# A change to a kernel

A Trainium2 kernel in raw Bass. Each change is traced through the code before it is run; then its result is given, and at the end why.

## The inputs

From the reference program:

~~~python
kernel_name = 'mk_seq_postln_d1_jaxref_r4_309a5f'
~~~

The reference program's inputs, by name, type and shape:

~~~text
L0_attn_x: float32 [8, 512, 256]
L0_attn_in_proj_w: float32 [512, 256]
L0_attn_in_proj_b: float32 [512]
L0_attn_conv_w: float32 [256, 1, 4]
L0_attn_conv_b: float32 [256]
L0_attn_bc_w: float32 [32, 256]
L0_attn_bc_b: float32 [32]
L0_attn_dt_w: float32 [256, 256]
L0_attn_dt_b: float32 [256]
L0_attn_A_log: float32 [256, 16]
L0_attn_D: float32 [256]
L0_attn_out_w: float32 [256, 256]
L0_attn_out_b: float32 [256]
L0_attn_ln_g: float32 [256]
L0_attn_ln_b: float32 [256]
L0_ffn_router_weight: float32 [8, 256]
L0_ffn_router_bias: float32 [8]
L0_ffn_gate_up_proj: float32 [8, 1024, 256]
L0_ffn_gate_up_proj_bias: float32 [8, 1024]
L0_ffn_down_proj: float32 [8, 256, 512]
L0_ffn_down_proj_bias: float32 [8, 256]
~~~

## The kernel

This version passes the check below. Parts that the changes do not touch are left out, as marked.

~~~python
from contextlib import ExitStack
import numpy as np
import concourse.bass as bass
from concourse import mybir
F32 = mybir.dt.float32
F32R = mybir.dt.float32r
BF16 = mybir.dt.bfloat16
U32 = mybir.dt.uint32
I32 = mybir.dt.int32
ALU = mybir.AluOpType
ACT = mybir.ActivationFunctionType
AX = mybir.AxisListType
P = 128
SEQS, LEN, D = 8, 512, 256
TOKENS = SEQS * LEN
STATE, TAPS = 16, 4
HALVES = D // P
CHPG = P // STATE
GROUPS = D // CHPG
SLOTS = STATE
TT = LEN // P
EPS = 1e-5
E, TOPK, INNER = 8, 4, 512
ALPHA, LIMIT = 1.702, 7.0
TOP = ALPHA * LIMIT / (1.0 + float(np.exp(-ALPHA * LIMIT)))
TILE = 512
SUBS = TILE // P
# ... lines 28 to 30 left out
CH = INNER // P
KD = D // P
W_GU, W_D, W_B = KD * 2 * INNER, CH * D, 2 * CH + D
W_ALL = W_GU + W_D + W_B
class Seq:
    def __init__(self, half, off):
        self.off, self.half = off, half
        self.n = 2 * half + off
        self.p = off % 2
        self.use = half + off // 2
    def at(self, d):
        return Seq(self.half, self.off + d)
class Round:
    FIRST, LAST = -1, SEQS + 1
    LOOP = range(3, SEQS - 1)
    def __init__(self, seq, like):
        self.s, self.like = seq, like
        self.a = like + 1 < SEQS
        self.b = 0 <= like < SEQS
        self.c = 0 <= like - 1 < SEQS
        self.d = 0 <= like - 2 < SEQS
        self.next_b = 0 <= like + 1 < SEQS
        self.e = 0 <= like - 3 < SEQS - 1
        self.last = like == Round.LAST
# ... lines 55 to 66 stand in the diff
        yield Round(Seq(0, i), i)
    with eng.Fori(lo // 2, hi // 2) as half:
        for off in range(2):
            yield Round(Seq(half, lo % 2 + off), lo + off)
    for i in range(hi, Round.LAST + 1):
        yield Round(Seq(0, i), i)
def constants():
    p = np.arange(P)
# ... lines 75 to 80 stand in the diff
    e = np.arange(E)
    c["lower"] = np.broadcast_to(e[None, :] < e[:, None], (P, E, E))
    c["upper"] = np.broadcast_to(e[None, :] > e[:, None], (P, E, E))
    c["slot"] = np.broadcast_to(np.arange(TOPK)[:, None], (P, TOPK, E))
    c["queue"] = np.broadcast_to(e * QUEUE, (P, E))
    c["token"] = p[:, None] + P * np.arange(TT)[None, :]
    c["spill"] = TOKENS + SUBS * p[:, None] + np.arange(SUBS)[None, :]
    c["tile"] = np.broadcast_to(np.arange(PLANNED)[:, None], (P, PLANNED, E))
    return {k: np.ascontiguousarray(np.broadcast_to(v, v.shape), dtype=np.float32).reshape(P, -1) for k, v in c.items()}
TILES = TOKENS * TOPK // TILE + E
PLANNED = TILES + 2
CONSTANTS = constants()
class Steps:
    def __init__(self, eng, sem, use, per):
        self.eng, self.sem, self.base, self.per, self.k = eng, sem, use * per, per, 0
    def then(self, ins):
        self.k += 1
        ins.then_inc(self.sem, 1)
        self.eng.wait_ge(self.sem, self.base + self.k)
    def step(self, ins):
        self.k += 1
        k = self.k
        ins.then_inc(self.sem, 1)
        yield
        self.eng.wait_ge(self.sem, self.base + k)
def weave(*chains):
    chains = list(chains)
    while chains:
        for c in list(chains):
# ... lines 110 to 119 stand in the diff
def build(nc, ctx, ins, out):
    def sem(name):
        return ctx.enter_context(nc.semaphore(name))
    def sb(name, *shape, dt=F32, at=ctx):
        return at.enter_context(nc.sbuf_tensor(name, [P, *shape], dt))
    def part(tensor, at, *shape):
        n = int(np.prod(shape))
        letters = "abc"[:len(shape)]
        text = f"p ({' '.join(letters)}) -> p {' '.join(letters)}"
        return tensor[:, at:at + n].rearrange(text, **dict(zip(letters, shape)))
    def ps(name, cols, at=ctx):
        return at.enter_context(nc.psum_tensor(name, [P, cols], F32))
    queues = nc.dram_tensor("queues", [E * QUEUE + TILE, ROW], F32).ap()
    total = nc.dram_tensor("total", [TOKENS + TILE, D], F32).ap()
    bc_rows = nc.dram_tensor("bc_rows", [2, STATE, 2, LEN], F32).ap()
    GU = KD * 2 * INNER
    NWE = GU + CH * D
    total_rows = total[0:TOKENS, :].rearrange("(s t p) d -> s p t d", t=TT, p=P)
    out_rows = out.rearrange("s (t p) d -> s p t d", p=P)
    base = sb("base", E)
    small = sb("small", sum(int(np.prod(shape)) for _, *shape in SMALL))
    at, small_parts = 0, {}
# ... lines 142 to 149 stand in the diff
    row_i = sb("row_i", PLANNED, dt=I32)
    base_i = sb("base_i", E, dt=I32)
    pairs_i = sb("pairs_i", 1, dt=I32)
    first_raw = sb("first_raw", W_ALL)
    first_wh = sb("first_wh", NWE, dt=F32R)
    first_wl = sb("first_wl", NWE, dt=F32R)
    first_rows = sb("first_rows", SUBS, ROW)
    one = ctx.enter_context(ExitStack())
    IN, DT_, OUT, BC = 0, 2 * D, 3 * D, 4 * D
# ... lines 159 to 165 stand in the diff
    skip_w = sb("skip_w", HALVES, P, at=one)
    before = sb("before", P, dt=BF16, at=one)
    ones = sb("ones", P, dt=BF16, at=one)
    A = KD * LEN
    xt = part(first_raw, 0, KD, LEN)
    x = sb("x", TT, D, at=one)
    xpad = part(first_raw, 2 * A, HALVES, TAPS - 1 + LEN)
    xc = [sb(f"xc{i}", HALVES, LEN, at=one) for i in range(2)]
    sg = [sb(f"sg{i}", HALVES, LEN, at=one) for i in range(2)]
    relu = part(first_raw, A, HALVES, LEN)
    expo = sb("expo", HALVES, LEN, at=one)
    rest = sb("rest", HALVES, LEN, at=one)
# ... lines 178 to 184 stand in the diff
    read = sb("read", 4, 2, LEN, at=one)
    y = sb("y", HALVES, LEN, at=one)
    z = sb("z", TT, D, at=one)
    stats = sb("stats", 2, TT, 6, at=one)
# ... lines 189 to 192 left out
    x1t = sb("x1t", KD, LEN, at=one)
    logp = x1t
# ... lines 195 to 202 left out
    spot = sb("spot", TT, TOPK, E, at=one)
    spot_sum = sb("spot_sum", TT, TOPK, at=one)
    index = [sb(f"index{i}", TT * TOPK, dt=U32, at=one) for i in range(2)]
    pone = ctx.enter_context(ExitStack())
    p_bank = [ps(f"p_bank{i}", 512, at=pone) for i in range(2)]
# ... lines 208 to 214 stand in the diff
    bank_read = [sem(f"bank_read{i}") for i in range(2)]
    s_silu, s_exp, s_log, s_rest0, s_rest, s_sum, s_dt, s_u = (
        sem(n) for n in ("s_silu", "s_exp", "s_log", "s_rest0", "s_rest", "s_sum", "s_dt", "s_u"))
    s_put = [sem(f"s_put{i}") for i in range(2)]
    s_rep = [sem(f"s_rep{i}") for i in range(RING)]
    s_order, s_decay, s_bu, s_state, s_read, s_added = (
# ... lines 221 to 226 stand in the diff
    s_scat = [sem(f"s_scat{i}") for i in range(2)]
# ... lines 228 to 236 stand in the diff
    PAIRS = SLOTS // 2
    def arrived(eng, s, t):
        pair = t // 2
        eng.wait_ge(s_rep[pair % RING], 16 * (PAIRS // RING * s.n + pair // RING + 1))
    def of_state(t, which):
        return bc[t // 2 % RING][:, t % 2, which, :].unsqueeze(1).broadcast_to([P, 2, LEN])
    def flat(ap):
        return ap.rearrange("p a b -> p (a b)")
    def full(eng, r, name):
        bank, n = r.block(name)
        eng.wait_ge(bank_full[bank], n)
        return p_bank[bank], bank_read[bank]
# ... lines 249 to 255 left out
    s_rows = [sem(f"s_rows{i}") for i in range(2)]
    s_tr, s_tok, s_share = sem("s_tr"), sem("s_tok"), sem("s_share")
    s_ends = sem("s_ends")
    s_tload, s_plan, s_tables, s_pad = sem("s_tload"), sem("s_plan"), sem("s_tables"), sem("s_pad")
    s_w = [sem(f"s_w{i}") for i in range(2)]
    s_wh, s_wl, s_bias = sem("s_wh"), sem("s_wl"), sem("s_bias")
    s_gu, s_down = sem("s_gu"), sem("s_down")
    def make_padding(dve):
        dve.memset(pad[:, :, :], 0.0).then_inc(s_ends, 1)
        dve.wait_ge(s_ends, 1)
        dve.tensor_copy(pad[:, :, COL_TOKEN].bitcast(I32), c_spill[:, :]).then_inc(s_ends, 1)
    def plan(dve):
        dve.wait_ge(s_tload, 16)
        steps = Steps(dve, s_plan, 0, 15)
# ... lines 270 to 278 left out
        for i, edge in enumerate((upto, first)):
            last = dve.tensor_tensor(past[:, i, :, :], edge[:, :].unsqueeze(1).broadcast_to([P, PLANNED, E]),
# ... lines 281 to 299 left out
    def copy_weights(act, t, part):
        if part == 0:
            act.wait_ge(s_w[t.p], 16 * (t.use + 1))
# ... lines 303 to 305 left out
        at = slice(part * GU // 2, (part + 1) * GU // 2) if part < 2 else slice(GU, NWE)
        act.activation(wh[t.p][:, at], raw_w[t.p][:, at], ACT.Copy).then_inc(s_wh, 1)
    def rest_of_weights(dve, t, part):
# ... lines 309 to 313 left out
        at = slice(part * GU // 2, (part + 1) * GU // 2) if part < 2 else slice(GU, NWE)
        last = dve.tensor_tensor(wl[t.p][:, at], raw_w[t.p][:, at], wh[t.p][:, at].bitcast(F32), ALU.subtract)
        if part > 0:
            last.then_inc(s_wl, 1)
# ... lines 318 to 323 left out
    def load_rows(sp, t):
# ... lines 325 to 327 left out
        after(sp, s_tr, KD * (t.n - 1))
        sp.dma_start(xq[t.p][:, :, :], queues[bass.ds(row, TILE), :].rearrange("(p a) c -> p a c", a=SUBS))\
          .then_inc(s_rows[t.p], 16)
    def write_spare_rows(sp):
        sp.dma_start(queues[E * QUEUE:, :].rearrange("(p a) c -> p a c", a=SUBS), pad[:, :, :]).then_inc(s_pad, 16)
        sp.dma_start(total[TOKENS:, :].rearrange("(p a) d -> p a d", a=SUBS), pad[:, :, 0:D]).then_inc(s_pad, 16)
    def write_ends(sp, some):
        for e in some:
# ... lines 336 to 354 stand in the diff
            return p_bank[bank], bank_full[bank]
        def product(out, weight, rhs, stop=True):
            for k in range(KD):
                mm = pe.matmul(out, weight(k), rhs(k), start=(k == 0), stop=(k == KD - 1 and stop))
            return mm
        def columns(at, n):
            return lambda k: w[:, k, at:at + n]
        def project(r, m):
            bank, done = block(r, f"in{m}")
            if m == 0:
# ... lines 365 to 370 stand in the diff
                pe.wait_ge(bank_read[src], n)
            b, _ = r.block(f"cv{h}")
            for j in some:
                mm = pe.matmul(p_bank[b][:, :], taps[:, TAPS * h + j, :], xpad[:, h, j:j + LEN],
                               start=(j == 0), stop=(j == TAPS - 1))
            if TAPS - 1 in some:
# ... lines 377 to 383 stand in the diff
            n = SLOTS * s.n + t
            if t == 0:
                after(pe, s_y, s.n)
                for h in range(HALVES):
                    pe.matmul(p_y[h][:, :], skip_w[:, h, :], xc[s.p][:, h, :], start=True, stop=False)
            pe.wait_ge(s_read, n + 1)
            for h in range(HALVES):
                mm = pe.matmul(p_y[h][:, :], ident[:, :], read[:, t % 4, h, :], start=False, stop=(t == SLOTS - 1))
            mm.then_inc(s_added, 1)
        def project_out(r, b):
            bank, done = block(r, f"o{b}")
            s = r.s.at(-1)
            if b == 0:
                pe.wait_ge(s_y, s.n + 1)
            for i in range(2):
# ... lines 399 to 405 stand in the diff
            s = r.s.at(-2)
            pe.wait_ge(s_x1, s.n + 1)
            for t in range(TT):
                mm = pe.transpose(bank[:, t * P:(t + 1) * P], rows[s.p][:, t, k * P:(k + 1) * P], ident[:, :])
            mm.then_inc(done, 1)
        def route(r):
            bank, done = block(r, "rt")
            for k in range(KD):
                src, n = r.block(f"tr{k}")
                pe.wait_ge(bank_read[src], n)
            for t in range(TT):
                for k in range(KD):
                    mm = pe.matmul(bank[:, t * E:(t + 1) * E], x1t[:, k, t * P:(t + 1) * P], wr[:, k, :],
                                   start=(k == 0), stop=(k == KD - 1))
            mm.then_inc(done, 1)
        def count(r):
            bank, done = block(r, "cnt")
            pe.wait_ge(s_chosen, r.s.at(-2).n + 1)
            pe.matmul(bank[:, 0:(TT + 1) * E], before[:, :], flat(chosen[:, :, :]), start=True, stop=False,
                      skip_group_check=True)
            for t in range(TT):
                n = TT - t
                mm = pe.matmul(bank[:, (t + 1) * E:(TT + 1) * E], ones[:, :],
                               chosen[:, t:t + 1, :].broadcast_to([P, n, E]), start=False, stop=(t == TT - 1),
                               skip_group_check=True)
            mm.then_inc(done, 1)
        for r in rounds(pe):
            for t in range(SLOTS):
# ... lines 434 to 443 left out
                if r.a and t == 3:
                    convolve(r, 0, range(TAPS))
                if r.d and t == 3:
                    count(r)
                if r.a and t in (4, 5):
                    half = TAPS // 2 * (t - 4)
# ... lines 450 to 461 stand in the diff
                    if t == 2 and r.like == 0:
# ... lines 463 to 475 stand in the diff
            if m == 2:
                after(act, s_y, s.n - 1)
            to = xpad[:, m, TAPS - 1:TAPS - 1 + LEN] if m < 2 else sg[s.p][:, m - 2, :]
            act.activation(to, bank[:, :], ACT.Identity, bias=b_in[:, m:m + 1]).then_inc(done, 1)
        def store_conv(r, h):
            s = r.s.at(1)
            bank, done = full(act, r, f"cv{h}")
            after(act, s_added, SLOTS * (s.n - 2) + 1)
            act.activation(xc[s.p][:, h, :], bank[:, :], ACT.Identity, bias=b_conv[:, h:h + 1]).then_inc(done, 1)
        def silu(r):
            s = r.s.at(1)
            for name in ("cv0", "cv1"):
                bank, n = r.block(name)
                act.wait_ge(bank_read[bank], n)
            act.activation(flat(xc[s.p][:, :, :]), flat(xc[s.p][:, :, :]), ACT.Silu).then_inc(s_silu, 1)
        def silu_gate(r):
            s = r.s.at(1)
            for name in ("in2", "in3"):
                bank, n = r.block(name)
                act.wait_ge(bank_read[bank], n)
            act.activation(flat(sg[s.p][:, :, :]), flat(sg[s.p][:, :, :]), ACT.Silu).then_inc(s_silu, 1)
        def store_dt(r, h):
            bank, done = full(act, r, f"dt{h}")
            if h == 0 and r.b:
                act.wait_ge(s_dt, r.s.n + 1)
            act.activation(relu[:, h, :], bank[:, :], ACT.Relu, bias=b_dt[:, h:h + 1])
            act.activation(expo[:, h, :], bank[:, :], ACT.Abs, bias=b_dt[:, h:h + 1]).then_inc(done, 1)
        def softplus(r):
            s = r.s.at(1)
            bank, n = r.block("dt1")
# ... lines 506 to 520 stand in the diff
            if t == 0:
                act.wait_ge(s_dt, s.n + 1)
            for h in range(HALVES):
                act.activation(decay[t % 2][:, h, 1:LEN], dt[s.p][:, h, 1:LEN], ACT.Exp, scale=rate[:, h, t:t + 1])\
                   .then_inc(s_decay, 1)
        def load_x(r):
            s = r.s
            after(act, s_residual, s.n - 1)
            act.dma_start(x[:, :, :], ins["x"][bass.ds(s.n, 1), :, :].rearrange("s (t p) d -> (s p) t d", p=P))\
               .then_inc(s_x, 16)
        def start_total(r):
            s = r.s.at(-1)
            act.wait_ge(s_x1, s.n + 1)
            act.dma_start(total_rows[bass.ds(s.n, 1), :, :, :].rearrange("s p t d -> (s p) t d"),
                          rows[s.p][:, :, 0:D]).then_inc(s_total[s.p], 16)
        def apply_norm(s, which, to, done):
            act.wait_ge(s_rstd, 4 * s.n + 2 * which + 2)
            for t in range(TT):
                last = act.activation(to[:, t, 0:D], z[:, t, :], ACT.Identity, bias=neg_mean[:, which, t:t + 1],
                                      scale=rstd[:, which, t:t + 1])
            last.then_inc(done, 1)
# ... lines 542 to 545 left out
        def store_x1t(r, k):
            bank, done = full(act, r, f"tr{k}")
            act.wait_ge(s_sum, SEQS if not r.a else r.s.n + 1)
            act.activation(x1t[:, k, :], bank[:, :], ACT.Copy).then_inc(done, 1)
        def router_exp(r):
            s = r.s.at(-2)
            act.wait_ge(s_rexp, 2 * s.n + 1)
            act.activation(flat(ex[:, :, :]), flat(ex[:, :, :]), ACT.Exp).then_inc(s_rexp, 1)
        for r in rounds(act):
            for t in range(SLOTS):
# ... lines 556 to 568 left out
                if r.like == Round.FIRST and t == SLOTS - 1:
                    act.wait_ge(s_set_dve, SET_DVE)
                if r.next_b and t == SLOTS - 1:
                    decays(r.s.at(1), 0)
                if r.d and t == 0:
                    store_x1t(r, 0)
                    store_x1t(r, 1)
                if r.a and t == 2:
                    store_in(r, 0)
# ... lines 578 to 589 stand in the diff
                    load_x(r)
                if r.c and t == 14:
# ... lines 592 to 605 stand in the diff
        dve.tensor_copy(before[:, :], c_before)
        dve.tensor_copy(ones[:, :], ones_f)
        dve.memset(scrap[:, 2:3], 0.0).then_inc(s_left, 1)
        dve.memset(chosen[:, :, :], 0.0)
        for h in range(HALVES):
            dve.tensor_scalar(skip_w[:, h, :], ident[:, :], skip[:, h:h + 1], None, ALU.mult)
        for h in range(2):
            last = dve.memset(rows[h][:, :, :], 0.0)
# ... lines 614 to 637 stand in the diff
            dve.wait_ge(s_silu, 2 * s.n + 1)
            after(dve, s_bu, SLOTS * s.n)
            dve.tensor_tensor(p_u[:, :], flat(dt[s.p][:, :, :]), flat(xc[s.p][:, :, :]), ALU.mult).then_inc(s_u, 1)
        def weigh_inputs(r, t):
            s = r.s
# ... lines 643 to 646 left out
            dve.tensor_tensor(p_bu[:, :].rearrange("p (a b) -> p a b", a=2), p_u[:, :].rearrange("p (a b) -> p a b", a=2),
                              of_state(t, 0), ALU.mult).then_inc(s_bu, 1)
        def scan(s, t):
# ... lines 650 to 653 left out
            dve.tensor_tensor_scan(flat(state[t % 4][:, :, :]), flat(decay[t % 2][:, :, :]), p_bu[:, :],
                                   0.0, ALU.mult, ALU.add).then_inc(s_state, 1)
        def gate(r):
# ... lines 657 to 659 left out
            for h in range(HALVES):
                last = dve.tensor_tensor(y[:, h, :], p_y[h][:, :], sg[s.p][:, h, :], ALU.mult)
            last.then_inc(s_y, 1)
        def add_input(r, b):
# ... lines 664 to 670 stand in the diff
            for t in range(TT):
                last = dve.bn_stats(stats[:, which, t, :], z[:, t, :])
            last.then_inc(s_stats, 1)
        def moments(s, which):
            steps = Steps(dve, s_norm, 2 * s.n + which, NORM_STEPS)
            dve.wait_ge(s_stats, 2 * s.n + which + 1)
            dve.memset(scrap[:, 0:1], 0.0)
            for t in range(TT):
                last = dve.bn_aggr(mv[:, which, t, :], stats[:, which, t, :])
# ... lines 680 to 683 left out
        def first_statistics(r):
            s = r.s.at(-1)
            for b in range(2):
                bank, n = r.block(f"o{b}")
                dve.wait_ge(bank_read[bank], n)
            statistics(s, 0)
        def residual(r):
            s = r.s.at(-1)
            dve.wait_ge(s_scaled, s.n + 1)
            dve.tensor_tensor(flat(z[:, :, :]), flat(z[:, :, :]), flat(x[:, :, :]), ALU.add).then_inc(s_residual, 1)
            dve.wait_ge(s_residual, s.n + 1)
            statistics(s, 1)
        def rank_experts(r, steps):
            s = r.s.at(-2)
            bank, done = full(dve, r, "rt")
            dve.tensor_tensor(lg[:, :, :], bank[:, 0:TT * E].rearrange("p (t e) -> p t e", e=E),
                              b_router[:, :].unsqueeze(1).broadcast_to([P, TT, E]), ALU.add).then_inc(done, 1)
            b, n = r.block("rt")
            dve.wait_ge(bank_read[b], n)
# ... lines 703 to 711 left out
            dve.tensor_scalar(chosen[:, 0:TT, :], rank[:, :, :], float(TOPK), None, ALU.is_lt).then_inc(s_chosen, 1)
# ... lines 713 to 725 left out
        def take_counts(r, steps):
            bank, done = full(dve, r, "cnt")
            steps.then(dve.tensor_tensor(place[:, :, :], bank[:, 0:TT * E].rearrange("p (t e) -> p t e", e=E),
                                         base[:, :].unsqueeze(1).broadcast_to([P, TT, E]), ALU.add))
            dve.tensor_tensor(base[:, :], base[:, :], bank[:, TT * E:(TT + 1) * E], ALU.add).then_inc(done, 1)
# ... lines 731 to 737 left out
        for r in rounds(dve):
            for t in range(SLOTS):
# ... lines 740 to 754 left out
                if r.last and t == 4:
                    b, n = r.block("cnt")
                    dve.wait_ge(bank_read[b], n)
                    dve.tensor_copy(base_i[:, :], base[:, :]).then_inc(s_ends, 1)
                if r.d and t == 5:
                    weave(weigh_experts(r, route_steps), places(r, route_steps))
                    assert route_steps.k == ROUTE_STEPS
                    dve.tensor_copy(index[r.s.at(-2).p][:, :], flat(spot_sum[:, :, :])).then_inc(s_index, 1)
                if r.c and t in (7, 8):
                    add_input(r, t - 7)
# ... lines 765 to 773 stand in the diff
                if r.a and t == SLOTS - 1:
                    drive(r)
                if r.b:
                    scan(r.s, t)
    def pool_stage1(pool):
        pool.wait_ge(s_set_dve, SET_DVE)
        def read_state(s, t):
# ... lines 781 to 783 left out
            pool.tensor_tensor(read[:, t % 4, :, :], state[t % 4][:, :, :], of_state(t, 1), ALU.mult).then_inc(s_read, 1)
        def power(s, which):
# ... lines 786 to 788 left out
            pool.tensor_tensor(neg_mean[:, which, :], neg_mean[:, which, :], rstd[:, which, :], ALU.mult)\
                .then_inc(s_rstd, 1)
        def scale(r):
            s = r.s.at(-1)
            pool.wait_ge(s_normed1, s.n + 1)
# ... lines 794 to 801 stand in the diff
                after(pool, s_scrap, s.n)
                pool.tensor_tensor(scrap[:, 1:2], neg_half[:, 0:1], neg_half[:, 0:1], ALU.mult).then_inc(s_scrap, 1)
            for i in some:
                pool.indirect_dma_start(queues, bass.IndirectOffsetOnAxis(ap=index[s.p][:, i:i + 1], axis=0),
                                        rows[s.p][:, i // TOPK, :], None).then_inc(s_scat[s.p], 16)
        SCATTERS_BEFORE = {7: (1,), 10: (3, 4), 13: (5, 6)}
        SCATTERS_AFTER = {6: (0,), 8: (2,), 14: (7,), 15: (8,)}
        def release_rows(r):
            s = r.s.at(-3)
            pool.wait_ge(s_scat[s.p], 16 * TT * TOPK * (s.use + 1))
            pool.wait_ge(s_total[s.p], 16 * (s.use + 1))
            pool.wait_ge(s_left, s.n + 1)
            pool.tensor_tensor(scrap[:, 2:3], neg_half[:, 0:1], neg_half[:, 0:1], ALU.mult).then_inc(s_left, 1)
        for r in rounds(pool):
            for t in range(SLOTS):
# ... lines 817 to 821 left out
                    read_state(r.s, t - 1)
                if r.e and t < 7:
                    scatter(r.s.at(-3), range(t + 9, t + 10))
                if r.d and t in SCATTERS_AFTER:
# ... lines 826 to 834 stand in the diff
                    power(r.s.at(-1), 1)
            if r.last:
                scatter(r.s.at(-2), range(9, TT * TOPK))
    def sp_stage1(sp):
        def load_sequence(r):
            s = r.s.at(1)
            if r.like > Round.FIRST:
                bank, n = Round(r.s.at(-1), r.like - 1).block("in3")
                sp.wait_ge(bank_full[bank], n)
            sp.dma_start(xt[:, :, :], ins["x_t"][bass.ds(s.n, 1), :, :].rearrange("s (k p) l -> (s p) k l", p=P))\
              .then_inc(s_xt, 16)
# ... lines 846 to 858 stand in the diff
              .then_inc(s_rep[pair % RING], 16)
        for i in range(Round.FIRST, SEQS):
            r = Round(Seq(0, i), i)
# ... lines 862 to 867 stand in the diff
                if r.b:
                    replicate(r.s, pair)
            if r.a:
                put(r)
    with nc.Block() as block:
        @block.tensor
        def _(pe):
            pe_stage1(pe)
        @block.scalar
        def _(act):
# ... lines 878 to 880 left out
        @block.vector
        def _(dve):
            dve_stage1(dve)
            plan(dve)
            for i in range(2):
                rest_of_weights(dve, Seq(0, 0), i)
        @block.gpsimd
        def _(pool):
            pool_stage1(pool)
# ... lines 890 to 896 stand in the diff
            sp.wait_ge(s_ends, 3)
            write_ends(sp, range(E // 2))
            sp.wait_ge(s_tables, 1)
            load_weights(sp, Seq(0, 0))
            write_ends(sp, range(E // 2, E))
            for i in range(2):
                sp.wait_ge(s_total[i], 16 * (SEQS // 2))
                sp.wait_ge(s_scat[i], 16 * TT * TOPK * (SEQS // 2))
# ... lines 905 to 913 left out
    bias = [sb(f"bias{i}", 2, CH, at=two) for i in range(2)]
# ... lines 915 to 930 left out
    s_scrap2 = sem("s_scrap2")
    s_xh, s_xl = sem("s_xh"), sem("s_xl")
    s_up, s_clip, s_a, s_ah, s_al = (sem(n) for n in ("s_up", "s_clip", "s_a", "s_ah", "s_al"))
    s_o, s_scaled_o = sem("s_o"), sem("s_scaled_o")
    s_add = [sem(f"s_add{i}") for i in range(2)]
# ... lines 936 to 945 left out
    def pe_stage2(pe):
        last_p = last_pair(pe)
        def transpose_tile(t):
            pe.wait_ge(s_rows[t.p], 16 * (t.use + 1))
            after(pe, s_xl, KD * t.n)
            for k in range(KD):
                for a in range(SUBS):
                    mm = pe.transpose(p_x[k][:, a * P:(a + 1) * P], xq[t.p][:, a, k * P:(k + 1) * P], ident[:, :])
                mm.then_inc(s_tr, 1)
        def up_projection(t, i):
            n = CH * t.n + i
            if i == 0:
                pe.wait_ge(s_xl, KD * (t.n + 1))
                pe.wait_ge(s_wl, 2 * t.n + 1)
            after(pe, s_up, n - 1)
            for to, at in ((p_g[i % 2], i * P), (p_up[i % 2], INNER + i * P)):
                for k in range(KD):
                    c = k * 2 * INNER + at
                    for m, (w, v) in enumerate(((wh, xh), (wh, xl), (wl, xh))):
                        mm = pe.matmul(to[:, :], w[t.p][:, c:c + P], v[t.p][:, k, :],
                                       start=(k == 0 and m == 0), stop=(k == KD - 1 and m == 2))
            mm.then_inc(s_gu, 1)
        def down_projection(t, i):
# ... lines 969 to 975 left out
            for a in range(SUBS):
                to = p_o[a // 2][:, (a % 2) * D:(a % 2 + 1) * D]
                for m, (v, w) in enumerate(((ah, wh), (ah, wl), (al, wh))):
                    mm = pe.matmul(to, v[:, i, a * P:(a + 1) * P], w[t.p][:, c:c + D],
                                   start=(i == 0 and a % 2 == 0 and m == 0), stop=(i == CH - 1 and m == 2),
                                   skip_group_check=True)
            mm.then_inc(s_down, 1)
# ... lines 983 to 995 left out
    def act_stage2(act):
        last_p = last_pair(act)
        def copy_tile(t, k):
            act.wait_ge(s_tr, KD * t.n + k + 1)
            if k == 0:
                after(act, s_gu, CH * (t.n - 1))
            act.activation(xh[t.p][:, k, :], p_x[k][:, :], ACT.Copy).then_inc(s_xh, 1)
# ... lines 1003 to 1012 left out
        def copy_product(t, i):
# ... lines 1014 to 1016 left out
            act.activation(ah[:, i, :], a_v[i % 2][:, :], ACT.Copy).then_inc(s_ah, 1)
        def copy_share(t, expert):
            act.wait_ge(s_rows[t.p], 16 * (t.use + 1))
            act.activation(share[t.p][:, :], xq[t.p][:, :, bass.ds(expert + COL_WEIGHT, 1)].rearrange("p a b -> p (a b)"),
                           ACT.Copy).then_inc(s_share, 1)
        def weigh_output(t):
            act.wait_ge(s_share, t.n + 1)
            for a in range(SUBS):
                if a % 2 == 0:
                    act.wait_ge(s_o, 2 * t.n + a // 2 + 1)
                last = act.activation(o_v[t.p][:, a, :], o_v[t.p][:, a, :], ACT.Copy, scale=share[t.p][:, a:a + 1])
            last.then_inc(s_scaled_o, 1)
# ... lines 1029 to 1056 left out
    def dve_stage2(dve):
        last_p = last_pair(dve)
        def read_bias(t):
            dve.wait_ge(s_w[t.p], 16 * (t.use + 1))
# ... lines 1061 to 1063 left out
        def rest_of_tile(t, k):
            dve.wait_ge(s_xh, KD * t.n + k + 1)
# ... lines 1066 to 1071 left out
        def rest_of_product(t, i):
            n = CH * t.n + i
            dve.wait_ge(s_ah, n + 1)
            dve.tensor_tensor(al[:, i, :], a_v[i % 2][:, :], ah[:, i, :].bitcast(F32), ALU.subtract).then_inc(s_al, 1)
# ... lines 1076 to 1080 left out
        def copy_tokens(t):
            dve.wait_ge(s_rows[t.p], 16 * (t.use + 1))
            after(dve, s_add[t.p], ADDS * t.use)
            dve.tensor_copy(tok[t.p][:, :], xq[t.p][:, :, COL_TOKEN].bitcast(I32)).then_inc(s_tok, 1)
        def read_output(t):
            for b in range(2):
                if b == 0:
                    dve.wait_ge(s_down, CH * (t.n + 1))
                dve.scalar_tensor_tensor(o_v[t.p][:, 2 * b:2 * b + 2, :], p_o[b][:, :].rearrange("p (a d) -> p a d", d=D),
                                         1.0 / ALPHA, b_down[t.p][:, :].unsqueeze(1).broadcast_to([P, 2, D]),
                                         ALU.mult, ALU.add).then_inc(s_o, 1)
# ... lines 1092 to 1114 left out
    def pool_stage2(pool):
        last_p = last_pair(pool)
        def add_output(t):
            if t.off != 0 or not isinstance(t.half, int):
                last = t.at(-1)
                pool.wait_ge(s_add[last.p], ADDS * (last.use + 1))
# ... lines 1121 to 1123 left out
            pool.tensor_tensor(scrap[:, 1:2], neg_half[:, 0:1], neg_half[:, 0:1], ALU.mult).then_inc(s_scrap2, 1)
# ... lines 1125 to 1139 left out
    with nc.Block() as block:
        @block.tensor
        def _(pe):
            pe_stage2(pe)
        @block.scalar
        def _(act):
            act_stage2(act)
        @block.vector
        def _(dve):
            dve_stage2(dve)
        @block.gpsimd
        def _(pool):
            pool_stage2(pool)
        @block.sync
        def _(sp):
# ... lines 1155 to 1168 left out
        sem(n) for n in ("s_stats3", "s_mv3", "s_eps3", "s_pow3", "s_rstd3", "s_normed", "s_store"))
    with nc.Block() as block:
        @block.sync
        def _(sp):
# ... lines 1173 to 1177 left out
        def _(dve):
            for s in range(SEQS + 2):
                if s < SEQS:
                    dve.wait_ge(s_sums[s], 16)
                    for t in range(TT):
                        last = dve.bn_stats(stats3[:, s, t, :], sums[s][:, t, :])
                    last.then_inc(s_stats3, 1)
                if 0 <= s - 1 < SEQS:
                    dve.wait_ge(s_stats3, s)
                    for t in range(TT):
                        last = dve.bn_aggr(mv3[:, s - 1, t, :], stats3[:, s - 1, t, :])
# ... lines 1189 to 1195 left out
        def _(pool):
# ... lines 1197 to 1202 left out
        def _(act):
            for s in range(SEQS):
                act.wait_ge(s_rstd3, s + 1)
                for t in range(TT):
                    last = act.activation(sums[s][:, t, :], sums[s][:, t, :], ACT.Identity,
                                          bias=neg_mean3[:, s, t:t + 1], scale=rstd3[:, s, t:t + 1])
# ... lines 1209 to 1212 left out
def kernel(**inputs):
# ... lines 1214 to 1221 left out
    small = {
# ... lines 1223 to 1229 left out
        "b_bc": np.ascontiguousarray(np.tile(i["bc_b"].reshape(2, STATE), (1, CHPG)).T),
# ... lines 1231 to 1250 left out
    ins = {k: nc.dram_tensor(f"in_{k}", a.shape, mybir.dt.from_np(a.dtype), kind="ExternalInput").ap()
# ... lines 1252 to 1256 left out
~~~

## The check

Each version is built for the chip and then run in the instruction-level simulator with its race detector on. The run must end, and the outputs must be finite and agree with the reference within bounds. A version can fail by a data race, a semaphore race, a deadlock, NaN or inf, wrong values, a read of memory that it has not written, or a refusal by the build. The simulator fills memory that was never written with NaN and refuses most reads of bytes that still belong to an earlier tile. The race detector takes semaphore waits and drains, with what follows from them, as order. Queue order serves between TensorE's matmuls and transposes, except in the row-tile case below; on another engine it does not order a compute instruction's write after an earlier compute instruction's read, whatever the distance. It also counts as data races, when nothing orders them, two engines on one PSUM bank and 32-partition quadrant, reads included; two matmuls from different row tiles of one tiling mode into one bank and quadrant; and two Pool instructions in which different Q7 cores both read or both write the same 16 partitions, the cores being counted from each operand's start partition. A wait on an engine's compute instruction covers its earlier compute instructions. Most reads of SBUF or PSUM bytes last written under another tensor's name are refused, padding included.

## Change 1, to the kernel above

~~~diff
--- before.py
+++ after.py
@@ -55,12 +55,12 @@
     def blocks(self):
         d, a, c = self.d, self.a, self.c
         return (["tr0", "tr1", "rt"] * d + ["in0", "in1", "cv0"] * a + ["cnt"] * d + ["cv1"] * a + ["o0", "o1"] * c
-                + ["dt0", "dt1", "bb", "cc", "in2", "in3"] * a)
+                + ["bc", "dt0", "dt1", "in2", "in3"] * a)
     def block(self, name):
-        before = sum(len(Round(Seq(0, i), i).blocks()) for i in range(Round.FIRST, self.like))
-        k = before + self.blocks().index(name)
-        per = len(self.blocks()) // 2
-        return k % 2, k // 2 + 1 + (0 if isinstance(self.s.half, int) else per * (self.s.n - self.like))
+        start = sum(len(Round(Seq(0, i), i).blocks()) for i in range(Round.FIRST, self.like))
+        k = start + self.blocks().index(name)
+        turns = 0 if isinstance(self.s.half, int) else self.s.half - Round.LOOP.start // 2
+        return k % 2, k // 2 + 1 + len(self.blocks()) * turns
 def rounds(eng):
     lo, hi = Round.LOOP.start, Round.LOOP.stop
     for i in range(Round.FIRST, lo):
@@ -75,6 +75,7 @@
     col = np.arange(P)
     c = {}
     c["pick"] = (p[:, None] < STATE) & (col[None, :] == CHPG * p[:, None] + CHPG - 1)
+    c["b_or_c"] = p[:, None] // STATE == np.arange(2)[None, :]
     c["ident"] = p[:, None] == col[None, :]
     c["before"] = p[:, None] < col[None, :]
     c["ones"] = np.ones((P, P))
@@ -110,10 +111,10 @@
             if next(c, "end") == "end":
                 chains.remove(c)
 NW = 2 * D + D + D + 2 * STATE
-SMALL = (("wr", KD, E), ("ident", P), ("lower", E, E), ("upper", E, E), ("slot", TOPK, E),
-         ("queue", E), ("spill", SUBS), ("token", TT), ("rate", GROUPS), ("b_bc", 2), ("b_in", 4), ("b_conv", HALVES),
-         ("b_dt", HALVES), ("skip", HALVES), ("taps", HALVES, TAPS), ("ln_g", D), ("ln_b", D),
-         ("b_router", E))
+FIRST_SMALL = (("ident", P), ("rate", GROUPS), ("b_bc", 2), ("b_or_c", 2), ("b_in", 4), ("b_conv", HALVES),
+               ("b_dt", HALVES), ("skip", HALVES), ("taps", HALVES, TAPS))
+SMALL = FIRST_SMALL + (("wr", KD, E), ("lower", E, E), ("upper", E, E), ("slot", TOPK, E), ("queue", E),
+                       ("spill", SUBS), ("token", TT), ("ln_g", D), ("ln_b", D), ("b_router", E))
 def program(nc, ins, out):
     with ExitStack() as ctx:
         build(nc, ctx, ins, out)
@@ -142,8 +143,9 @@
     for name, *shape in SMALL:
         small_parts[name] = part(small, at, *shape)
         at += int(np.prod(shape))
-    (wr, ident, lower, upper, slot, c_queue, c_spill, token, raw_rate, b_bc, b_in, b_conv, b_dt, skip, tap,
+    (ident, raw_rate, b_bc, b_or_c, b_in, b_conv, b_dt, skip, tap, wr, lower, upper, slot, c_queue, c_spill, token,
      ln_g, ln_b, b_router) = small_parts.values()
+    FIRST_COLS = sum(int(np.prod(shape)) for _, *shape in FIRST_SMALL)
     scrap = sb("scrap", 3)
     neg_half = sb("neg_half", TT)
     expert_i = sb("expert_i", PLANNED, dt=I32)
@@ -159,7 +161,7 @@
     w = sb("w", KD, NW, at=one)
     taps = sb("taps", HALVES * TAPS, P, at=one)
     set_up = sb("set_up", 2 * P + D, at=one)
-    c_before, ones_f, b_out = set_up[:, 0:P], set_up[:, P:2 * P], set_up[0:1, 2 * P:2 * P + D]
+    c_before, ones_f, b_out = set_up[:, 0:P], set_up[:, P:2 * P], set_up[:, 2 * P:2 * P + D]
     reorder = sb("reorder", P, at=one)
     rate_t = sb("rate_t", HALVES, P, at=one)
     rate = sb("scan_rate", HALVES, STATE, at=one)
@@ -178,7 +180,11 @@
     RING = 4
     bc = [part(tile, 0, 2, 2, LEN).bitcast(F32) for tile in (first_wh, first_wl)]
     bc += [sb(f"bc{i}", 2, 2, LEN, at=one) for i in range(2, RING)]
-    bc_out = sb("bc_out", 2, LEN, at=one)
+    bc_out = sb("bc_out", LEN, at=one)
+    b_bc2 = sb("b_bc2", 1, at=one)
+    b_rest = sb("b_rest", D, at=one)
+    b_part = sb("b_part", D, dt=BF16, at=one)
+    b_parts = sb("b_parts", D, dt=BF16, at=one)
     dt = [sb(f"dt{i}", HALVES, LEN, at=one) for i in range(2)]
     decay = [sb(f"decay{i}", 2, LEN, at=one) for i in range(2)]
     state = [sb(f"state{i}", 2, LEN, at=one) for i in range(4)]
@@ -208,7 +214,7 @@
     p_u = ps("p_u", HALVES * LEN, at=pone)
     p_bu = ps("p_bu", 2 * LEN, at=pone)
     p_y = [ps(f"p_y{i}", LEN, at=pone) for i in range(2)]
-    s_const, s_raw = sem("s_const"), sem("s_raw")
+    s_first, s_const, s_raw = sem("s_first"), sem("s_const"), sem("s_raw")
     s_set_dve, s_set_act, s_set_pool = sem("s_set_dve"), sem("s_set_act"), sem("s_set_pool")
     s_xt, s_x = sem("s_xt"), sem("s_x")
     bank_full = [sem(f"bank_full{i}") for i in range(2)]
@@ -221,6 +227,7 @@
         sem(n) for n in ("s_order", "s_decay", "s_bu", "s_state", "s_read", "s_added"))
     s_y = sem("s_y")
     s_norm, s_rstd, s_normed1, s_scaled, s_x1 = (sem(n) for n in ("s_norm", "s_rstd", "s_normed1", "s_scaled", "s_x1"))
+    s_offset, s_t = sem("s_offset"), sem("s_t")
     s_route, s_rexp, s_chosen, s_index = (sem(n) for n in ("s_route", "s_rexp", "s_chosen", "s_index"))
     s_scrap = sem("s_scrap")
     s_left = sem("s_left")
@@ -228,9 +235,12 @@
     s_total = [sem(f"s_total{i}") for i in range(2)]
     s_stats, s_residual = sem("s_stats"), sem("s_residual")
     NORM_STEPS, ROUTE_STEPS = 2, 13
-    loads = [(w[:, 0, :], ins["weights"][0]), (small[:, :], ins["small"]), (w[:, 1, :], ins["weights"][1]),
-             (set_up[:, :], ins["set_up"]), (reorder[:, :], ins["pick"])]
-    SETUP = 16 * len(loads)
+    first_loads = [(w[:, k, 0:DT_], ins["weights"][k, :, 0:DT_]) for k in range(KD)]
+    first_loads.append((small[:, 0:FIRST_COLS], ins["small"][:, 0:FIRST_COLS]))
+    loads = [(w[:, k, DT_:NW], ins["weights"][k, :, DT_:NW]) for k in range(KD)]
+    loads += [(reorder[:, :], ins["pick"]), (small[:, FIRST_COLS:], ins["small"][:, FIRST_COLS:]),
+              (set_up[:, :], ins["set_up"])]
+    FIRST_SETUP, SETUP = 16 * len(first_loads), 16 * len(loads)
     def after(eng, s, n):
         if not isinstance(n, int) or n > 0:
             eng.wait_ge(s, n)
@@ -336,19 +346,21 @@
             row = sp.value_load(base_i[0:1, e:e + 1], min_val=e * QUEUE, max_val=e * QUEUE + TOKENS)
             sp.dma_start(queues[bass.ds(row, TILE), :].rearrange("(p a) c -> p a c", a=SUBS), pad[:, :, :]).then_inc(s_pad, 16)
     def pe_stage1(pe):
-        pe.wait_ge(s_const, SETUP)
-        for h in range(HALVES):
-            mm = pe.transpose(p_y[h][0:STATE, 0:P], raw_rate[:, STATE * h:STATE * (h + 1)], ident[:, :])
-        mm.then_inc(s_order, 1)
-        pe.wait_ge(s_set_act, 1)
-        for h in range(HALVES):
-            for a in reversed(range(CHPG)):
-                shift = CHPG - 1 - a
-                mm = pe.matmul(p_u[0:P - shift, STATE * h:STATE * (h + 1)], reorder[0:STATE, shift:P],
-                               rate_t[0:STATE, h, STATE * a:STATE * (a + 1)], start=(a == CHPG - 1), stop=(a == 0),
-                               skip_group_check=True)
-        mm.then_inc(s_order, 1)
-        pe.wait_ge(s_set_dve, 1)
+        pe.wait_ge(s_first, FIRST_SETUP)
+        def order_rate():
+            pe.wait_ge(s_const, SETUP)
+            for h in range(HALVES):
+                mm = pe.transpose(p_y[h][0:STATE, 0:P], raw_rate[:, STATE * h:STATE * (h + 1)], ident[:, :])
+            mm.then_inc(s_order, 1)
+        def place_rate():
+            pe.wait_ge(s_set_act, 1)
+            for h in range(HALVES):
+                for a in reversed(range(CHPG)):
+                    shift = CHPG - 1 - a
+                    mm = pe.matmul(p_u[0:P - shift, STATE * h:STATE * (h + 1)], reorder[0:STATE, shift:P],
+                                   rate_t[0:STATE, h, STATE * a:STATE * (a + 1)], start=(a == CHPG - 1), stop=(a == 0),
+                                   skip_group_check=True)
+            mm.then_inc(s_order, 1)
         def block(r, name):
             bank, n = r.block(name)
             after(pe, bank_read[bank], n - 1)
@@ -365,6 +377,8 @@
                 pe.wait_ge(s_xt, 16 * (r.s.at(1).n + 1))
             product(bank[:, :], columns(IN + m * P, P), lambda k: xt[:, k, :]).then_inc(done, 1)
         def convolve(r, h, some):
+            if r.like == Round.FIRST:
+                pe.wait_ge(s_set_dve, 1)
             if 0 in some:
                 bank, _ = block(r, f"cv{h}")
                 src, n = r.block(f"in{h}")
@@ -377,7 +391,7 @@
                 mm.then_inc(bank_full[b], 1)
         def from_xc(r, name, at, n):
             bank, done = block(r, name)
-            if name == "dt0":
+            if name == "bc":
                 pe.wait_ge(s_silu, 2 * r.s.at(1).n + 1)
             product(bank[0:n, :], columns(at, n), lambda k: xc[r.s.at(1).p][:, k, :]).then_inc(done, 1)
         def sum_states(s, t):
@@ -399,7 +413,7 @@
                 to = bank[:, i * D:(i + 1) * D]
                 at = (2 * b + i) * P
                 product(to, lambda k: y[:, k, at:at + P], columns(OUT, D), stop=False)
-                mm = pe.matmul(to, ones_f[0:1, :], b_out, start=False, stop=True)
+                mm = pe.matmul(to, ones[0:3, :], b_parts[0:3, :], start=False, stop=True)
             mm.then_inc(done, 1)
         def transpose_rows(r, k):
             bank, done = block(r, f"tr{k}")
@@ -450,12 +464,14 @@
                     convolve(r, 1, range(half, half + TAPS // 2))
                 if r.c and t in (6, 7):
                     project_out(r, t - 6)
+                if r.like == Round.FIRST and t == 5:
+                    order_rate()
                 if r.a and t == 8:
+                    from_xc(r, "bc", BC, 2 * STATE)
                     for i in range(HALVES):
                         from_xc(r, f"dt{i}", DT_ + i * P, P)
-                if r.a and t == 9:
-                    for i in range(2):
-                        from_xc(r, ("bb", "cc")[i], BC + STATE * i, STATE)
+                if r.like == Round.FIRST and t == 9:
+                    place_rate()
                 if r.a and t in (10, 11):
                     project(r, t - 8)
                 if t >= 2 and r.b:
@@ -463,13 +479,15 @@
                         pe.wait_ge(s_set_dve, SET_DVE)
                     sum_states(r.s, t - 2)
     def act_stage1(act):
-        act.wait_ge(s_const, SETUP)
-        act.wait_ge(s_order, 1)
-        for h in range(HALVES):
-            last = act.activation(rate_t[0:STATE, h, :], p_y[h][0:STATE, 0:P], ACT.Copy)
-        last.then_inc(s_set_act, 1)
-        act.wait_ge(s_order, 2)
-        act.activation(flat(rate[:, :, :]), p_u[:, 0:GROUPS], ACT.Exp).then_inc(s_set_act, 1)
+        act.wait_ge(s_first, FIRST_SETUP)
+        def rate_rows():
+            act.wait_ge(s_order, 1)
+            for h in range(HALVES):
+                last = act.activation(rate_t[0:STATE, h, :], p_y[h][0:STATE, 0:P], ACT.Copy)
+            last.then_inc(s_set_act, 1)
+        def rate_exp():
+            act.wait_ge(s_order, 2)
+            act.activation(flat(rate[:, :, :]), p_u[:, 0:GROUPS], ACT.Exp).then_inc(s_set_act, 1)
         def store_in(r, m):
             s = r.s.at(1)
             bank, done = full(act, r, f"in{m}")
@@ -506,15 +524,21 @@
             act.wait_ge(bank_read[bank], n)
             act.activation(flat(expo[:, :, :]), flat(expo[:, :, :]), ACT.Exp, scale=-1.0).then_inc(s_exp, 1)
             act.wait_ge(s_exp, s.n + 1)
+            if r.like == Round.FIRST:
+                rate_exp()
+            act.activation(flat(rest[:, :, :]), flat(expo[:, :, :]), ACT.Identity, bias=1.0).then_inc(s_t, 1)
+            act.wait_ge(s_t, s.n + 1)
             if r.d:
                 full(act, r, "rt")
-            act.activation(flat(logp[:, :, :]), flat(expo[:, :, :]), ACT.Ln, bias=1.0).then_inc(s_log, 1)
-        def store_bc(r, i):
+            act.activation(flat(logp[:, :, :]), flat(rest[:, :, :]), ACT.Ln).then_inc(s_log, 1)
+        def store_bc(r):
             s = r.s.at(1)
-            bank, done = full(act, r, ("bb", "cc")[i])
+            bank, done = full(act, r, "bc")
             if r.b:
-                act.wait_ge(s_put[r.s.p], 32 * (r.s.use + 1))
-            act.activation(bc_out[0:STATE, i, :], bank[0:STATE, :], ACT.Identity, bias=b_bc[0:STATE, i:i + 1])\
+                act.wait_ge(s_put[r.s.p], 16 * (r.s.use + 1))
+            if r.like == Round.FIRST:
+                act.wait_ge(s_set_dve, 2)
+            act.activation(bc_out[0:2 * STATE, :], bank[0:2 * STATE, :], ACT.Identity, bias=b_bc2[0:2 * STATE, 0:1])\
                .then_inc(done, 1)
         def decays(s, t):
             after(act, s_state, SLOTS * s.n + t - 1)
@@ -578,12 +602,12 @@
                     store_in(r, 1)
                 if r.a and t == 3:
                     store_conv(r, 0)
+                if r.like == Round.FIRST and t == 6:
+                    rate_rows()
                 if r.a and t == 8:
+                    store_bc(r)
                     store_dt(r, 0)
                     store_dt(r, 1)
-                if r.a and t == 9:
-                    store_bc(r, 0)
-                    store_bc(r, 1)
                 if r.c and t == 9:
                     apply_norm(r.s.at(-1), 0, z, s_normed1)
                 if r.b and t == 14:
@@ -592,14 +616,26 @@
                     second_norm(r)
                 if r.c and t == 15:
                     start_total(r)
-    SET_DVE = 3
+    SET_DVE = 4
     def dve_setup(dve):
-        dve.wait_ge(s_const, SETUP)
+        dve.wait_ge(s_first, FIRST_SETUP)
         for i in range(HALVES * TAPS):
             dve.tensor_scalar(taps[:, i, :], ident[:, :], tap[:, i // TAPS, i % TAPS:i % TAPS + 1], None, ALU.mult)
         for h in range(2):
             last = dve.memset(xpad[:, h, 0:TAPS - 1], 0.0)
         last.then_inc(s_set_dve, 1)
+        steps = Steps(dve, s_raw, 0, 10)
+        steps.then(dve.tensor_tensor(b_bc[:, :], b_bc[:, :], b_or_c[:, :], ALU.mult))
+        dve.tensor_reduce(b_bc2[:, :], b_bc[:, :], AX.X, ALU.add).then_inc(s_set_dve, 1)
+        dve.wait_ge(s_const, SETUP)
+        steps.then(dve.tensor_tensor(b_rest[:, :], b_out[:, :], ln_b[:, :], ALU.subtract))
+        steps.then(dve.memset(b_parts[:, :], 0.0))
+        for i in range(3):
+            steps.then(dve.tensor_copy(b_part[:, :], b_rest[:, :]))
+            if i < 2:
+                steps.then(dve.tensor_tensor(b_rest[:, :], b_rest[:, :], b_part[:, :], ALU.subtract))
+            steps.then(dve.scalar_tensor_tensor(b_parts[:, :], b_part[:, :], ident[:, i:i + 1], b_parts[:, :],
+                                                ALU.mult, ALU.add))
     def dve_setup_rest(dve):
         dve.memset(neg_half[:, :], -0.5)
         dve.tensor_copy(base[:, :], c_queue[:, :])
@@ -614,24 +650,23 @@
         last.then_inc(s_set_dve, 1)
         for h in range(2):
             dve.memset(decay[h][:, :, 0:1], 0.0)
+    def negate_rate(dve):
         dve.wait_ge(s_set_act, 2)
         dve.tensor_scalar(rate[:, :, :], rate[:, :, :], -1.0, None, ALU.mult).then_inc(s_set_dve, 1)
     def dve_stage1(dve):
         dve_setup(dve)
         def softplus_rest(r):
             s = r.s.at(1)
-            dve.wait_ge(s_exp, s.n + 1)
-            dve.tensor_scalar(flat(rest[:, :, :]), flat(expo[:, :, :]), 1.0, -1.0, ALU.add, ALU.add).then_inc(s_rest0, 1)
+            dve.wait_ge(s_t, s.n + 1)
+            dve.scalar_tensor_tensor(flat(rest[:, :, :]), flat(rest[:, :, :]), -1.0, flat(expo[:, :, :]),
+                                     ALU.add, ALU.subtract).then_inc(s_rest, 1)
             dve.wait_ge(s_log, s.n + 1)
             dve.tensor_tensor(flat(relu[:, :, :]), flat(relu[:, :, :]), flat(logp[:, :, :]), ALU.add).then_inc(s_sum, 1)
-            dve.wait_ge(s_rest0, s.n + 1)
-            dve.tensor_tensor(flat(rest[:, :, :]), flat(expo[:, :, :]), flat(rest[:, :, :]), ALU.subtract)\
-               .then_inc(s_rest, 1)
         def scan_inputs(r):
             s = r.s.at(1)
             dve.wait_ge(s_sum, s.n + 1)
             dve.wait_ge(s_rest, s.n + 1)
-            dve.tensor_tensor(flat(dt[s.p][:, :, :]), flat(relu[:, :, :]), flat(rest[:, :, :]), ALU.add).then_inc(s_dt, 1)
+            dve.tensor_tensor(flat(dt[s.p][:, :, :]), flat(relu[:, :, :]), flat(rest[:, :, :]), ALU.subtract).then_inc(s_dt, 1)
         def drive(r):
             s = r.s.at(1)
             dve.wait_ge(s_dt, s.n + 1)
@@ -664,7 +699,7 @@
             s = r.s.at(-1)
             bank, done = full(dve, r, f"o{b}")
             if b == 0:
-                dve.wait_ge(s_x, 16 * (s.n + 1))
+                dve.wait_ge(s_offset, s.n + 1)
             dve.tensor_tensor(flat(z[:, 2 * b:2 * b + 2, :]), bank[:, :], flat(x[:, 2 * b:2 * b + 2, :]), ALU.add)\
                .then_inc(done, 1)
         def statistics(s, which):
@@ -765,9 +800,11 @@
                 if r.c and t == 8:
                     first_statistics(r)
                     weave(moments(r.s.at(-1), 0))
-                if r.a and t == 10:
+                if r.a and t == (11 if r.b else 10):
                     softplus_rest(r)
-                if r.a and t == 11:
+                if r.like == Round.FIRST and t == 11:
+                    negate_rate(dve)
+                if r.a and t == 13:
                     scan_inputs(r)
                 if r.c and t == 12:
                     residual(r)
@@ -794,8 +831,10 @@
             pool.tensor_tensor(z[:, :, :], z[:, :, :], ln_g[:, :].unsqueeze(1).broadcast_to([P, TT, D]), ALU.mult)\
                 .then_inc(s_scaled, 1)
         def add_offset(r):
-            pool.wait_ge(s_stats, 2 * r.s.at(-1).n + 1)
-            pool.tensor_tensor(x[:, :, :], x[:, :, :], ln_b[:, :].unsqueeze(1).broadcast_to([P, TT, D]), ALU.add)
+            s = r.s.at(-1)
+            pool.wait_ge(s_x, 16 * (s.n + 1))
+            pool.tensor_tensor(x[:, :, :], x[:, :, :], ln_b[:, :].unsqueeze(1).broadcast_to([P, TT, D]), ALU.add)\
+                .then_inc(s_offset, 1)
         def scatter(s, some):
             if 0 in some:
                 pool.wait_ge(s_index, s.n + 1)
@@ -826,9 +865,10 @@
                     scatter(r.s.at(-2), SCATTERS_AFTER[t])
                 if r.e and t == 7:
                     release_rows(r)
+                if r.c and t == 3:
+                    add_offset(r)
                 if r.c and t == 9:
                     power(r.s.at(-1), 0)
-                    add_offset(r)
                 if r.c and t == 10:
                     scale(r)
                 if r.c and t == 13:
@@ -846,13 +886,12 @@
         def put(r):
             s = r.s.at(1)
             after(sp, s_read, SLOTS * (s.n - 1))
-            for i, name in enumerate(("bb", "cc")):
-                bank, n = r.block(name)
-                sp.wait_ge(bank_read[bank], n)
-                sp.dma_start(bc_rows[s.p, :, i, :], bc_out[0:STATE, i, :]).then_inc(s_put[s.p], 16)
+            bank, n = r.block("bc")
+            sp.wait_ge(bank_read[bank], n)
+            sp.dma_start(bc_rows[s.p, :, :, :].rearrange("n i l -> i n l"), bc_out[0:2 * STATE, :]).then_inc(s_put[s.p], 16)
         def replicate(s, pair):
             if pair == 0:
-                sp.wait_ge(s_put[s.p], 32 * (s.use + 1))
+                sp.wait_ge(s_put[s.p], 16 * (s.use + 1))
             after(sp, s_read, SLOTS * s.n + 2 * (pair - RING + 1))
             rows_of = bc_rows[s.p, 2 * pair:2 * pair + 2, :, :]
             sp.dma_start(bc[pair % RING][:, :, :, :], rows_of.unsqueeze(0).broadcast_to([P, 2, 2, LEN]))\
@@ -862,6 +901,8 @@
             if r.a:
                 load_sequence(r)
             if r.like == Round.FIRST:
+                for to, src in first_loads:
+                    sp.dma_start(to, src).then_inc(s_first, 16)
                 for to, src in loads:
                     sp.dma_start(to, src).then_inc(s_const, 16)
             for pair in range(PAIRS):
@@ -890,7 +931,7 @@
         @block.sync
         def _(sp):
             sp_stage1(sp)
-            sp.wait_ge(s_put[1], 32 * (SEQS // 2))
+            sp.wait_ge(s_dt, SEQS)
             sp.dma_start(c_tile.rearrange("p a b -> p (a b)"), ins["tile"]).then_inc(s_tload, 16)
             sp.wait_ge(s_ends, 2)
             write_spare_rows(sp)
~~~

### Trace

1. The diff in order.
 - `blocks`: `bb`, `cc` become one `bc` placed before `dt0`. `block`: the loop offset is counted in pairs of rounds.
 - Constants: `b_or_c`. `SMALL` is split into first and later columns.
 - `b_out` becomes all partitions. `bc_out` loses its middle dimension. New: `b_bc2`, `b_rest`, `b_part`, `b_parts`.
 - Semaphores: `s_first`, `s_offset`, `s_t`. Loads are split into `first_loads` and `loads`.
 - PE: `order_rate` at t=5, `place_rate` at t=9, `bc` product at t=8, bias matmul from `ones` and `b_parts`.
 - ACT: `rate_rows`, `rate_exp`, a new Identity into `rest`, Ln from `rest`, `store_bc`.
 - DVE: `dve_setup`, `negate_rate`, `softplus_rest`, `scan_inputs` timing, `add_input` wait.
 - Pool: `add_offset` at t=3. SP: `put`, `replicate`, two load lists, a wait on `s_dt`.

2. Block numbering. A full round now has 3+3+1+1+2+5 = 15 blocks, an odd number, so parity flips each round. `LOOP` is 3..6, with half = 1, 2 and two rounds per trip, so a trip holds 30 blocks, 15 per bank. `turns = self.s.half - Round.LOOP.start // 2` gives 0 and 1, and `len(self.blocks()) * turns` adds 15. For like 3 the start is 9+9+11+15 = 44, so `tr0` is bank 0, n=23; on the next trip n=38, and round 5 by direct count starts at 74, giving 74//2+1 = 38. Agreement. The tail (6, 6, 4 blocks) uses ints. SP always holds `Seq(0, i)`, so `turns` is 0 there.

3. Issue order on PE against the list: `cv0` and `cnt` at t=3, `cv1` at 4 and 5, `o0`, `o1` at 6 and 7, then `bc`, `dt0`, `dt1` at 8, `in2`, `in3` at 10 and 11. ACT drains `bc` before `dt0`. The orders agree.

4. Does the rate setup, now spread through the first round, form a cycle? PE at t=5 needs `s_const`, from SP alone. ACT at t=6 waits `s_order` 1 and gives `s_set_act` 1. PE at t=9 waits for it and gives `s_order` 2. ACT in `softplus` waits for that, and `negate_rate` waits `s_set_act` 2 at t=11. Every edge goes forward. `p_u` is next written by `drive` on DVE at t=15, after `negate_rate` on the same queue has waited for the exponent. `convolve` waits `s_set_dve` 1, which `dve_setup` gives before its own `s_const` wait.

5. `s_set_dve` counts: memset 1, `tensor_reduce` 2, rest of setup 3, negation 4 = `SET_DVE`. `store_bc` wants 2 in the first round, given before `dve.wait_ge(s_const, SETUP)`. The `Steps` call says per=10, while the steps number 1+2+3+2+3 = 11; `use` is 0, so the base is 0 and the constant has no effect.

6. `b_parts`: zeroed, then row i receives `b_part` through `ident[:, i:i + 1]`; rows 0 to 2 sum to `b_out - ln_b`. Each in-place step is followed by its wait. PE reads it only after `s_y`, which DVE raises later. `add_offset` puts `ln_b` back into `x` before `add_input`, which waits `s_offset`. The sums agree. The host contents of `set_up` rows are left out.

7. `put`: `bc_out` row 16i+n goes to `bc_rows[s.p, n, i, :]`, permuted as "i n l". The element counts agree, 32×512. One side is 2×16×512 and the other 32×512; the printed lines do not show how the builder treats that. The 16-count waits match one DMA per put.

8. Softplus arithmetic. Let e be `expo` and t1 = e+1 rounded. `rest` = t1 by ACT; DVE makes (t1-1)-e; `scan_inputs` subtracts it from relu+ln(t1). The sign is right. `rest` and `expo` are reused in the next round: `store_dt` waits `s_dt` at `r.s.n + 1` when `r.b`, which covers the former `scan_inputs`.

9. Who touches `rest` between the Identity and `scan_inputs`? ACT: `act.activation(flat(rest[:, :, :]), ... ACT.Identity, bias=1.0).then_inc(s_t, 1)`, then `act.wait_ge(s_t, s.n + 1)`, then `act.activation(flat(logp[:, :, :]), flat(rest[:, :, :]), ACT.Ln).then_inc(s_log, 1)`: a read of all of `rest`. DVE: `dve.wait_ge(s_t, s.n + 1)`, then `dve.scalar_tensor_tensor(flat(rest[:, :, :]), flat(rest[:, :, :]), -1.0, ...)`: a write of all of `rest`. `dve.wait_ge(s_log, s.n + 1)` comes after that write. Before the change Ln read `expo`, which `softplus_rest` did not write. Is there another edge from Ln to the DVE write?

10. First, a round with `r.b`. `softplus_rest` runs at t=11, after `scan(r.s, 10)`. A scan depends on `decays` on ACT, and if those stand behind Ln on the queue, that wait would cover Ln. The deciding lines (650 to 653 and the ACT schedule) are left out, so these rounds stay open.

11. Next, the round `Round.FIRST`, like -1: b is false, so `softplus_rest` runs at t=10, with no scan before it. c and d are false too. The printed DVE waits before that point are `s_first`, `s_const`, its own `s_raw` and setup order, then `s_t` ≥ 1. None of these follows Ln. `s_set_act` 2 is waited for at t=11, afterwards, and `rate_exp` precedes Ln anyway. On ACT, Ln has only the same `s_t` ≥ 1 in front (`r.d` is false). Both instructions become ready at the same increment, and neither waits for the other. The Trainium skill's overview states that engines run in parallel with semaphores as the only order, so an ACT read and a DVE write of the same 4 KiB per partition of SBUF are unordered.

12. Ranking. Step 11 is met in the opening round, before any output, and on every schedule, since the missing edge does not depend on timing. Wrong logarithms could result as well, but the detector reports the pair first. The shape question of step 7 is the only rival, and rests on unseen builder behaviour. The expectation is a data race on `rest` between the Ln and `softplus_rest`.

Verdict before the run: it fails with a data race (chance of passing: 6 in 100).

### Result

The version failed with a data race.

~~~text
RaceCondition: Single-core race (core 0)
READ(rest) without proper synchronization with prior op WRITE(rest) which is DVE instruction #35, but this READ is only synchronized with DVE instructions through #12.
Prior Instruction I-1862 : DVE TensorScalarPtr wait:S[s_t]>=1 out=[dt.float32@rest_set:[[1024, 128], [1, 1024]]] in=[dt.float32@rest_set:[[1024, 128], [1, 1024]], -1, dt.float32@expo_set:[[1024, 128], [1, 1024]]] op0=AluOpType.add reverse0=False op1=AluOpType.subtract reverse1=False apply_transpose=False is_tensor_scalar_addr=False is_scalar_tensor_tensor=True is_tensor_tensor_scan=False negate_second_output=False  update:S[s_rest]++1
Current Instruction I-1026 : ACT Activation wait:S[s_t]>=1 out=[dt.float32@x1t_set:[[1024, 128], [1, 1024]]] in=[dt.float32@rest_set:[[1024, 128], [1, 1024]], 0, 1, 0] func=ActivationFunctionType.Ln  update:S[s_log]++1
~~~

## Trying a fix

Step 11 found it: I-1026 is the Ln reading `rest`, I-1862 (DVE #35) the in-place write, both behind `s_t` >= 1. The repair must put the write after `s_log`; moving the existing wait up does this in every round without another buffer.

~~~diff
--- before.py
+++ after.py
@@ -659,7 +659,7 @@
             s = r.s.at(1)
             dve.wait_ge(s_t, s.n + 1)
+            dve.wait_ge(s_log, s.n + 1)
             dve.scalar_tensor_tensor(flat(rest[:, :, :]), flat(rest[:, :, :]), -1.0, flat(expo[:, :, :]),
                                      ALU.add, ALU.subtract).then_inc(s_rest, 1)
-            dve.wait_ge(s_log, s.n + 1)
             dve.tensor_tensor(flat(relu[:, :, :]), flat(relu[:, :, :]), flat(logp[:, :, :]), ALU.add).then_inc(s_sum, 1)
         def scan_inputs(r):
~~~

The DVE write now follows the completed Ln read. No semaphore count or buffer changes. Ln never waits for `s_rest`, and DVE already waited for `s_log` before leaving `softplus_rest`, so no new cycle appears. The next Identity write stays behind `s_dt`. The main risk is a second fault hidden by this early race, such as the differing shapes in `put` or an ordering that rests on omitted lines. Chance of passing: 83 in 100.

The patched version passed the check.

The run confirms that the wait on `s_log` ahead of the write removes the reported race, and that no second fault stood behind it in the simulator; the patched version was not run on a chip. The patch cures the fault. It gives up the overlap of Ln with the DVE correction, which the version before the change allowed for its first step on `rest`. The try said that the repair must put the write after `s_log`. That holds only while the correction is written into `rest` and Ln reads `rest`. By the printed code it could go into `expo` instead, with `scan_inputs` reading it from there: the Identity that reads `expo` precedes `s_t`, Ln does not read it, and the next `store_dt` waits for `s_dt`. That would need no wait for `s_log` before the write; it was not run, and some lines are left out.

## Why change 1 failed

The deciding rule is the check's own: a read and a write of the same bytes on two engines must be ordered by semaphore waits or drains, with what follows from them, and a shared producer does not order its two consumers. The Trainium skill's overview backs it: engines synchronize only through semaphores. Before the change Ln read `expo`, which `softplus_rest` only read, so no such edge was needed between those two. A chip could be harmed too: if the write wins, Ln takes the logarithm of a rounding residue instead of 1 + e (not run).

The trace in hindsight. The verdict was right, and step 11 decided it. The recounts hold: 15 blocks per full round, n=23 then 38, 11 steps, 4 KiB per partition of `rest`. Step 10 rested on left-out lines and rightly stayed open; the result does not settle it, but in the patched version the wait on `s_log` orders the pair in every round, whatever those lines hold. Step 7's doubt about 2×16×512 against 32×512 closes: the failing version reached the race detector, and the patched version keeps that DMA and passes. Step 6 left the host contents of `set_up` open; the pass supports them.

To carry over. When a reader is moved onto a buffer that another engine updates in place, check that one of the two is ordered after the other, directly or through a chain of waits or drains, and not merely that both wait for the same producer. Test the first round too, where waits from steady-state work may be absent.
